# A change to a kernel

A Trainium2 kernel in raw Bass. Each change is traced through the code before it is run; then its result is given, and at the end why.

## The inputs

The reference program's inputs, by name, type and shape:

~~~text
x: float32 [32, 128, 128]
condB_deltat: float32 [32]
itok_B_0_6: int32 [32]
L0_cond_amplitudes: float32 [64]
L0_cond_frequencies: float32 [64]
L0_ffn_weight: float32 [128, 128]
L0_ffn_aux_weight1: float32 [128, 128]
L0_ffn_aux_weight2: float32 [128, 128]
L0_ffn_bias: float32 [128]
L1_cond_down_w: float32 [8, 128, 128]
L1_cond_down_b: float32 [8, 128]
L1_cond_up_w: float32 [8, 128, 128]
L1_cond_up_b: float32 [8, 128]
L1_cond_ln_g: float32 [8, 128]
L1_cond_ln_b: float32 [8, 128]
L1_ffn_Wr: float32 [8, 128]
L1_ffn_br: float32 [8]
L1_ffn_W1: float32 [8, 512, 128]
L1_ffn_b1: float32 [8, 512]
L1_ffn_W2: float32 [8, 128, 512]
L1_ffn_b2: float32 [8, 128]
~~~

## The kernel

This version passes the check below. Parts that the changes do not touch are left out, as marked.

~~~python
from contextlib import ExitStack
import concourse.bass as bass
from concourse import mybir
P = 128
BATCHES = 32
TOKENS = BATCHES * P
EXPERTS = 8
PROFILES = 8
FF = 512
CHUNKS = FF // P
BOTH_HALVES = 6
RES = 6
IDS = 12
BEHIND = 6
PADDED_AT = 3
CATCH_UP = (15, 21, 27)
ADDED_EARLY = 4
GB = 4
GROUPS = BATCHES // GB
GN = GB * P
PART = 2 * GB
PITCH = TOKENS + P
DUMMY = EXPERTS * PITCH
TILES = TOKENS // P + EXPERTS - 1
SOONER = 4
SOON = SOONER * GB - EXPERTS + 1
LATER = TILES - SOON
ROW = 260
ID = 2 * P
NO_TOKEN = float(1 << 20)
CW = 260
ROTS = 3
EP = EXPERTS + P
FOLDS = 2 * PROFILES
PER_BANK = 3
FOLD_STEPS = -(-FOLDS // PER_BANK)
PX1 = EXPERTS + P
PID = EXPERTS + 2 * P
PROW = EXPERTS + ROW
EB = FF + CHUNKS
EW = EB + P
EPS = 1e-5
F32 = mybir.dt.float32
I32 = mybir.dt.int32
BF16 = mybir.dt.bfloat16
ALU = mybir.AluOpType
ACT = mybir.ActivationFunctionType
AX = mybir.AxisListType
TWO_PI_A, TWO_PI_B, TWO_PI_C = 6.28125, 0.0019340515136718750, 1.2556659146e-06
PI_DOWN = 3.1415925
SP, PE, DVE = mybir.EngineType.SP, mybir.EngineType.PE, mybir.EngineType.DVE
ROUND = 1.5 * 2.0 ** 23
def adaln_moe(nc, xT, w0, bias0, waves, prof, cond, wr, br, w1, w2, b2, out):
    rows_d = nc.dram_tensor("expert_rows", (DUMMY + P, ROW), F32).ap()
    out_rows = out.rearrange("b s d -> (b s) d")
    with ExitStack() as ctx:
        def sb(name, shape, dt=F32):
            return ctx.enter_context(nc.sbuf_tensor(name, shape, dt))
        def sem(name):
            return ctx.enter_context(nc.semaphore(name))
        w0_s = sb("w0_s", [P, 3, P])
        t1 = sb("t1", [P, P])
        wp = sb("wp", [P, P])
        bias0_s = sb("bias0_s", [P, 1])
        prof_s = sb("prof_s", [1, BATCHES], I32)
        waves_s = sb("waves_s", [P, 2 + BATCHES])
        amp_s, freq_s, delta_s = waves_s[:, 0:1], waves_s[:, 1:2], waves_s[:, 2:]
        cond_s = sb("cond_s", [P, BATCHES, CW])
        gain_s = sb("gain_s", [P, PROFILES, 2])
        br_s = sb("br_s", [P, EXPERTS])
        w1_s = sb("w1_s", [P, EXPERTS, EW])
        w2_s = sb("w2_s", [P, EXPERTS, CHUNKS, P])
        route_ident = sb("route_ident", [P, EP])
        wr_s, ident = route_ident[:, 0:EXPERTS], route_ident[:, EXPERTS:EP]
        centre = sb("centre", [P, P])
        ones_f = sb("ones_f", [P, P])
        scaled = sb("scaled", [P, FOLDS, EP])
        fold = sb("fold", [P, FOLDS, EP])
        swap = sb("swap", [P, P])
        before = sb("before", [P, P], BF16)
        ones_b = sb("ones_b", [P, P], BF16)
        ones_8 = sb("ones_8", [1, EXPERTS])
        neg_half = sb("neg_half", [P, GB])
        falling = sb("falling", [P, GB, EXPERTS])
        area = sb("area", [P, EXPERTS])
        tau = sb("tau", [1, TILES])
        tau128 = sb("tau128", [1, TILES])
        pad = sb("pad", [P, ROW])
        trig = sb("trig", [P, 7, BATCHES])
        ang, turns, red, cosr, sin_t, cos_t, amp_t = (trig[:, i, :] for i in range(7))
        cs = sb("cs", [P, 2, BATCHES])
        rot_c = sb("rot_c", [P, ROTS, GB, P])
        rot = sb("rot", [P, ROTS, GB, P])
        x1T = sb("x1T", [P, GROUPS, GN])
        u = sb("u", [P, 2, GN])
        warm = sb("warm", [P, 2])
        tanh_s = sb("tanh_s", [P, 2, GN])
        zT = sb("zT", [P, 2, GN])
        yT = sb("yT", [P, 2, GN])
        stats = sb("stats", [P, 2, GB, 6])
        mv = sb("mv", [P, 2, GB, 2])
        vareps = sb("vareps", [P, 2, GB])
        rstd = sb("rstd", [P, 2, GB])
        payload = sb("payload", [P, BATCHES, PROW])
        top = sb("top", [P, GB])
        tied = sb("tied", [P, GB, EXPERTS])
        first = sb("first", [P, GB])
        onehot = sb("onehot", [P, 2, GB, EXPERTS], BF16)
        seen = sb("seen", [P, 2, EXPERTS], BF16)
        groupsum = sb("groupsum", [P, EXPERTS])
        place = sb("place", [P, GB, EXPERTS])
        slot = sb("slot", [P, BATCHES], I32)
        cnt_i = sb("cnt_i", [1, EXPERTS], I32)
        nt_i = sb("nt_i", [1, EXPERTS], I32)
        nt = sb("nt", [1, EXPERTS])
        capped = sb("capped", [1, 1 + EXPERTS])
        taken = sb("taken", [1, EXPERTS + 1])
        step_up = sb("step_up", [1, EXPERTS])
        taken_0 = sb("taken_0", [1, 1])
        cum = sb("cum", [1, EXPERTS])
        jump = sb("jump", [1, EXPERTS])
        past = sb("past", [1, TILES, EXPERTS])
        pastw = sb("pastw", [1, TILES, EXPERTS])
        tsum = sb("tsum", [1, TILES])
        esum = sb("esum", [1, TILES])
        pad_row = sb("pad_row", [1, EXPERTS], I32)
        tile_e = sb("tile_e", [1, TILES], I32)
        tile_r = sb("tile_r", [1, TILES], I32)
        rows = sb("rows", [P, 3, ROW])
        ids = sb("ids", [P, IDS], I32)
        zero_i = sb("zero_i", [P, 1], I32)
        tileT = sb("tileT", [P, 3, P])
        stage = sb("stage", [P, 3, EW])
        hT = sb("hT", [P, 3, FF])
        resid = sb("resid", [P, 3, P])
        res = sb("res", [P, RES, P])
        bank = [ctx.enter_context(nc.psum_tensor(f"bank{i}", [P, GN], F32)) for i in range(8)]
        ps_u, ps_h, ps_z, ps_y, ps_r = bank[0], bank[1], bank[2], bank[3], bank[7]
        ps_yr = bank[4]
        ps_xn = [bank[b][:, i * EP:(i + 1) * EP] for b in (5, 6) for i in range(GB // 2)]
        ps_fold = (bank[5], bank[4], bank[6])
        ps_x1 = ps_u
        ps_pre = ps_r[:, 64:64 + GB * EXPERTS]
        ps_cnt = ps_r[:, 128:128 + EXPERTS]
        ps_t = bank[2]
        ps_lo, ps_hi = bank[0], bank[1]
        ps_out = (bank[4], bank[6], bank[5])
        d_w0 = sem("d_w0")
        d_trig = sem("d_trig")
        d_prof = sem("d_prof")
        d_small = sem("d_small")
        d_x = [sem(f"d_x{g}") for g in range(GROUPS)]
        d_cond = [sem(f"d_cond{g}") for g in range(GROUPS)]
        d_experts = sem("d_experts")
        d_scatter = sem("d_scatter")
        d_late = sem("d_late")
        d_pads = sem("d_pads")
        d_dummy = sem("d_dummy")
        d_rows = [sem(f"d_rows{k}") for k in range(3)]
        d_res = [sem(f"d_res{k}") for k in range(RES)]
        s_const = sem("s_const")
        s_t1 = sem("s_t1")
        s_t1c = sem("s_t1c")
        s_wp = sem("s_wp")
        s_wpc = sem("s_wpc")
        s_chain = sem("s_chain")
        s_red = sem("s_red")
        s_amp = sem("s_amp")
        s_cs = sem("s_cs")
        s_sin = sem("s_sin")
        s_rotc0 = sem("s_rotc0")
        s_rotc = sem("s_rotc")
        s_rot = sem("s_rot")
        s_u = sem("s_u")
        s_uc = sem("s_uc")
        s_h = sem("s_h")
        s_tanh = sem("s_tanh")
        s_x1T = sem("s_x1T")
        s_x1 = sem("s_x1")
        s_x1c = sem("s_x1c")
        s_z = sem("s_z")
        s_zc = sem("s_zc")
        s_y = sem("s_y")
        s_yc = sem("s_yc")
        s_yr = sem("s_yr")
        s_stats = sem("s_stats")
        s_mv = sem("s_mv")
        s_var = sem("s_var")
        s_rstd = sem("s_rstd")
        s_centre = sem("s_centre")
        s_scaled = sem("s_scaled")
        s_fold = sem("s_fold")
        s_foldc = sem("s_foldc")
        s_foldbr = sem("s_foldbr")
        s_folded = sem("s_folded")
        s_xn = sem("s_xn")
        s_pick = sem("s_pick")
        s_groupsum = sem("s_groupsum")
        s_place = sem("s_place")
        s_onehot = sem("s_onehot")
        s_seen = sem("s_seen")
        s_pre = sem("s_pre")
        s_slot = sem("s_slot")
        s_counted = sem("s_counted")
        s_padrow = sem("s_padrow")
        s_table = sem("s_table")
        s_tiles = sem("s_tiles")
        s_experts = sem("s_experts")
        s_tT = sem("s_tT")
        s_tTc = sem("s_tTc")
        s_stage = sem("s_stage")
        s_hlo = sem("s_hlo")
        s_hhi = sem("s_hhi")
        s_hloc = sem("s_hloc")
        s_hhic = sem("s_hhic")
        s_out = sem("s_out")
        s_res = sem("s_res")
        s_taken = sem("s_taken")
        s_resid = sem("s_resid")
        PICKS = 4
        N_CONST = 18
        N_ALL = N_CONST + 1
        block = ctx.enter_context(nc.Block(no_gpsimd_drain=True))
        def loaded(engine, table, first, high, n=3):
            at = slice(first, first + n) if isinstance(first, int) else bass.ds(first, n)
            return nc.values_load_multi_w_load_instructions(
                table[0:1, at], engines=(engine,), min_val=0, max_val=high,
                skip_runtime_bounds_check_because="the table's values are in this range as they are made")[1]
        def cols(b):
            return slice(b % GB * P, b % GB * P + P)
        def in_turn(lags):
            for t in range(min(lags.values()), GROUPS + max(lags.values())):
                for stage_name, lag in lags.items():
                    if 0 <= t - lag < GROUPS:
                        yield stage_name, t - lag
        @block.sync
        def _(sp):
            sp.dma_start(waves_s[:, :], waves).then_inc(d_trig, 16)
            sp.dma_start(prof_s[:, :], prof.rearrange("(a n) -> a n", a=1)).then_inc(d_prof, 16)
            sp.dma_start(x1T[:, 0, :], xT[:, 0:GN]).then_inc(d_x[0], 16)
            sp.dma_start(x1T[:, 1, :], xT[:, GN:2 * GN]).then_inc(d_x[1], 16)
            sp.wait_ge(d_prof, 16)
            for g in range(GROUPS):
                profiles = nc.values_load_multi_w_load_instructions(
                    prof_s[0:1, g * GB:(g + 1) * GB], engines=(SP,), min_val=0, max_val=PROFILES - 1)[1]
                for b, p in enumerate(profiles, g * GB):
                    sp.dma_start(cond_s[:, b, :], cond[bass.ds(p, 1), :, :].rearrange("a p c -> (a p) c"))\
                        .then_inc(d_cond[g], 16)
                if g + 2 < GROUPS:
                    sp.dma_start(x1T[:, g + 2, :], xT[:, (g + 2) * GN:(g + 3) * GN]).then_inc(d_x[g + 2], 16)
            sp.dma_start(w1_s[:, :, 0:EB], w1).then_inc(d_experts, 16)
            sp.dma_start(w1_s[:, :, EB:EW], b2.partition_broadcast(P)).then_inc(d_experts, 16)
            sp.dma_start(w2_s[:, :, :, :], w2).then_inc(d_experts, 16)
            def load_rows(k, r):
                sp.dma_start(rows[:, k, :], rows_d[bass.ds(r, P), :]).then_inc(d_rows[k], 16)
            sp.wait_ge(s_tiles, 1)
            starts = loaded(SP, tile_r, 0, DUMMY)
            sp.wait_ge(d_scatter, 16 * SOONER * GB)
            for t in range(3):
                load_rows(t, starts[t])
            def slot_free(tiles_done):
                sp.wait_ge(s_tT, tiles_done)
                sp.wait_ge(s_taken, tiles_done)
                sp.wait_ge(s_resid, tiles_done)
            starts = loaded(SP, tile_r, 3, DUMMY)
            for k in range(3):
                slot_free(k + 1)
                load_rows(k, starts[k])
            starts = loaded(SP, tile_r, 6, DUMMY)
            for k in range(3):
                slot_free(k + 4)
                load_rows(k, starts[k])
                if k == 0:
                    sp.wait_ge(s_padrow, 1)
                    for r in loaded(SP, pad_row, 0, DUMMY - P, EXPERTS // 2):
                        sp.dma_start(rows_d[bass.ds(r, P), :], pad[:, :]).then_inc(d_pads, 16)
            def load_more(first, last):
                with sp.Fori(first, last) as j:
                    starts = loaded(SP, tile_r, j * 3 + 3, DUMMY)
                    for k in range(3):
                        slot_free(j * 3 + (k + 1))
                        load_rows(k, starts[k])
            sp.wait_ge(s_tiles, 2)
            sp.wait_ge(d_late, 16 * (BATCHES - SOONER * GB))
            sp.wait_ge(d_pads, 16 * EXPERTS)
            sp.wait_ge(d_dummy, 16)
            load_more(SOON // 3 - 1, TILES // 3 - 1)
        @block.gpsimd
        def _(pool):
            pool.memset(ident, 0.0).then_inc(s_const, 1)
            pool.memset(swap[:, :], 0.0).then_inc(s_const, 1)
            pool.memset(pad[:, :], 0.0).then_inc(s_const, 1)
            pool.memset(before[:, :], 1.0).then_inc(s_const, 1)
            pool.memset(ones_b[:, :], 1.0).then_inc(s_const, 1)
            pool.memset(neg_half[:, :], -0.5).then_inc(s_const, 1)
            pool.wait_ge(s_const, 6)
            pool.affine_select(out=ident, in_=ident, compare_op=ALU.not_equal, fill=1.0, base=0,
                               pattern=[[-1, P]], channel_multiplier=1).then_inc(s_const, 1)
            pairs = swap[:, :].rearrange("p (f two) -> p f two", two=2)
            pool.affine_select(out=pairs[:, :, 0], in_=pairs[:, :, 0], compare_op=ALU.not_equal, fill=-1.0,
                               base=-1, pattern=[[-2, P // 2]], channel_multiplier=1).then_inc(s_const, 1)
            pool.affine_select(out=pairs[:, :, 1], in_=pairs[:, :, 1], compare_op=ALU.not_equal, fill=1.0,
                               base=0, pattern=[[-2, P // 2]], channel_multiplier=1).then_inc(s_const, 1)
            def amplitudes(part):
                at = slice(part * PART, (part + 1) * PART)
                pool.tensor_tensor(amp_t[:, at], amp_s.broadcast_to((P, PART)), delta_s[:, at], ALU.pow)\
                    .then_inc(s_amp, 1)
            pool.wait_ge(d_trig, 16)
            amplitudes(0)
            amplitudes(1)
            amplitudes(2)
            amplitudes(3)
            def routing_constants():
                pool.affine_select(out=before[:, :], in_=before[:, :], compare_op=ALU.is_gt, fill=0.0, base=0,
                                   pattern=[[1, P]], channel_multiplier=-1).then_inc(s_const, 1)
                pool.memset(pad[:, ID:ID + 1].bitcast(I32), int(NO_TOKEN)).then_inc(s_const, 1)
                pool.iota(falling[:, :, :], pattern=[[0, GB], [-1, EXPERTS]], base=EXPERTS, channel_multiplier=0,
                          allow_small_or_imprecise_dtypes=True).then_inc(s_const, 1)
                pool.iota(area[:, :], pattern=[[PITCH, EXPERTS]], base=0, channel_multiplier=0,
                          allow_small_or_imprecise_dtypes=True).then_inc(s_const, 1)
                pool.iota(tau[:, :], pattern=[[1, TILES]], base=0, channel_multiplier=0,
                          allow_small_or_imprecise_dtypes=True).then_inc(s_const, 1)
                pool.iota(tau128[:, :], pattern=[[P, TILES]], base=0, channel_multiplier=0,
                          allow_small_or_imprecise_dtypes=True).then_inc(s_const, 1)
                pool.memset(payload[:, :, PID:PROW], 0.0).then_inc(s_const, 1)
# ... lines 326 to 331 left out
            def add_x(g):
                pool.wait_ge(s_tanh, g + 1)
                pool.wait_ge(s_u, g + 1)
                pool.tensor_tensor(x1T[:, g, :], x1T[:, g, :], tanh_s[:, g % 2, :], ALU.add).then_inc(s_x1T, 1)
            def deviation(g):
                pool.wait_ge(s_var, g + 1)
                pool.tensor_tensor(rstd[:, g % 2, :], vareps[:, g % 2, :], neg_half[:, :], ALU.pow)\
                    .then_inc(s_rstd, 1)
            def scatter(g, batches=range(GB)):
                pool.wait_ge(s_slot, g + 1)
                pool.wait_ge(s_xn, g + 1)
                pool.wait_ge(s_x1c, g + 1)
                pool.wait_ge(s_const, N_ALL)
                for b in (g * GB + i for i in batches):
                    pool.indirect_dma_start(
                        out=rows_d, out_offset=bass.IndirectOffsetOnAxis(ap=slot[:, b:b + 1], axis=0),
                        in_=payload[:, b, EXPERTS:], in_offset=None)\
                        .then_inc(d_scatter if g < SOONER else d_late, 16)
            last_token = pool.to_reg(TOKENS - 1)
            def take_ids(k, i, arrivals):
                pool.wait_ge(d_rows[k], arrivals)
                pool.tensor_tensor(ids[:, i:i + 1], rows[:, k, ID:ID + 1].bitcast(I32), zero_i[:, :], ALU.add)\
                    .then_inc(s_taken, 1)
            def store(k, i):
                pool.indirect_dma_start(
                    out=out_rows, out_offset=bass.IndirectOffsetOnAxis(ap=ids[:, i:i + 1], axis=0),
                    in_=res[:, k, :], in_offset=None, bounds_check=last_token, oob_is_err=False)\
                    .then_inc(d_res[k], 16)
            for stage_name, g in in_turn({"add": 0, "scatter": 4, "dev": 2, "rest": 4}):
                if stage_name == "add" and g < ADDED_EARLY:
                    add_x(g)
                if (stage_name, g) == ("add", 1):
                    routing_constants()
                if (stage_name, g) == ("scatter", GROUPS - 3):
                    for t in range(3):
                        take_ids(t, t, 16)
                if stage_name == "scatter" and g <= GROUPS - 3:
                    scatter(g, (0, 1))
                if stage_name == "dev":
                    deviation(g)
                if stage_name == "rest" and g <= GROUPS - 3:
                    scatter(g, (2, 3))
            def take(t):
                take_ids(t % 3, t % IDS, 16 * (t // 3 + 1))
            def store_tile(t):
                pool.wait_ge(s_res, t + 1)
                pool.wait_ge(s_taken, t + 1)
                store(t % RES, t % IDS)
# ... lines 380 to 397 left out
        def _(act):
# ... lines 399 to 407 left out
            act.wait_ge(s_wp, 1)
            nc.scalar.activation(wp[:, :], ps_h[:, 0:P], ACT.Copy).then_inc(s_wpc, 1)
            act.wait_ge(s_chain, 6)
            nc.scalar.activation(sin_t, red, ACT.Sin).then_inc(s_sin, 1)
            nc.scalar.activation(cos_t, cosr, ACT.Sin).then_inc(s_sin, 1)
            nc.scalar.activation(warm[:, 1:2], cosr[:, 0:1], ACT.Tanh)
            def cos_part(g):
                act.wait_ge(s_cs, 2 * (g * GB // PART + 1))
                if g >= ROTS:
                    act.wait_ge(s_rot, GB * (g - ROTS + 1))
                for i in range(GB):
                    op = nc.scalar.activation(rot_c[:, g % ROTS, i, :], ident, ACT.Copy,
                                              scale=cs[:, 0, g * GB + i:g * GB + i + 1])
                op.then_inc(s_rotc, 1)
            def copy_u(g):
                act.wait_ge(s_u, g + 1)
                if g >= 2:
                    act.wait_ge(s_h, g - 1)
                nc.scalar.activation(u[:, g % 2, :], ps_u[:, :], ACT.Copy).then_inc(s_uc, 1)
            def tanh(g):
                act.wait_ge(s_h, g + 1)
                if g >= 2:
                    act.wait_ge(s_x1T, g - 1)
                nc.scalar.activation(tanh_s[:, g % 2, :], ps_h[:, :], ACT.Tanh, bias=bias0_s[:, 0:1])\
                    .then_inc(s_tanh, 1)
            def copy_x1(g):
                act.wait_ge(s_x1, g + 1)
                nc.scalar.activation(payload[:, g * GB:(g + 1) * GB, PX1:PID],
                                     ps_x1[:, :].rearrange("p (b d) -> p b d", b=GB), ACT.Copy).then_inc(s_x1c, 1)
            def relu_z(g):
                act.wait_ge(s_z, g + 1)
                if g >= 2:
                    act.wait_ge(s_y, g - 1)
                for b in range(g * GB, g * GB + GB):
                    op = nc.scalar.activation(zT[:, g % 2, cols(b)], ps_z[:, cols(b)], ACT.Relu,
                                              bias=cond_s[:, b, 2 * P:2 * P + 1])
                op.then_inc(s_zc, 1)
            def copy_fold(k):
                n = min(PER_BANK, FOLDS - PER_BANK * k)
                act.wait_ge(s_fold, k + 1)
                nc.scalar.activation(fold[:, PER_BANK * k:PER_BANK * k + n, :].rearrange("p n c -> p (n c)"),
                                     ps_fold[k % 3][:, 0:n * EP], ACT.Copy).then_inc(s_foldc, 1)
            def copy_tile(k, tiles_done):
                act.wait_ge(s_tT, tiles_done)
                nc.scalar.activation(tileT[:, k, :], ps_t[:, k * P:(k + 1) * P], ACT.Copy).then_inc(s_tTc, 1)
            def relu_lo(k, tiles_done):
                act.wait_ge(s_hlo, tiles_done)
                for c in range(CHUNKS // 2):
                    op = nc.scalar.activation(hT[:, k, c * P:(c + 1) * P], ps_lo[:, c * P:(c + 1) * P],
                                              ACT.Relu, bias=stage[:, k, FF + c:FF + c + 1])
                op.then_inc(s_hloc, 1)
            def relu_all(t):
                act.wait_ge(s_hhi, t + 1)
                for c in range(CHUNKS // 2, CHUNKS):
                    op = nc.scalar.activation(hT[:, t % 3, c * P:(c + 1) * P], ps_hi[:, c * P:(c + 1) * P],
                                              ACT.Relu, bias=stage[:, t % 3, FF + c:FF + c + 1])
                op.then_inc(s_hhic, 1)
            act.wait_ge(d_small, 64)
            for stage_name, g in in_turn({"u": 0, "cos": -1, "tanh": 0, "z": 1, "x1": 1}):
                if stage_name == "z":
                    act.wait_ge(d_cond[g], 16 * GB)
                if (stage_name, g) != ("cos", 0):
                    {"u": copy_u, "tanh": tanh, "x1": copy_x1, "z": relu_z, "cos": cos_part}[stage_name](g)
                if (stage_name, g) == ("x1", 0):
                    for k in range(3):
                        copy_fold(k)
                if (stage_name, g) == ("tanh", 2):
                    for k in range(3, FOLD_STEPS):
                        copy_fold(k)
            act.wait_ge(s_tiles, 1)
            act.wait_ge(d_experts, 48)
            for t, e in enumerate(loaded(mybir.EngineType.Activation, tile_e, 0, EXPERTS - 1)):
                nc.scalar.activation(stage[:, t, :], w1_s[:, bass.ds(e, 1), :].rearrange("p a f -> p (a f)"),
                                     ACT.Copy).then_inc(s_stage, 1)
            copy_tile(0, 1)
            for t in range(BOTH_HALVES):
                relu_lo(t % 3, t + 1)
                relu_all(t)
                copy_tile((t + 1) % 3, t + 2)
                if t == PADDED_AT:
                    act.wait_ge(s_padrow, 1)
                    for r in loaded(mybir.EngineType.Activation, pad_row, EXPERTS // 2, DUMMY - P, EXPERTS // 2):
                        act.dma_start(rows_d[bass.ds(r, P), :], pad[:, :]).then_inc(d_pads, 16)
            for t in range(BOTH_HALVES, BOTH_HALVES + 2):
                relu_lo(t % 3, t + 1)
                copy_tile((t + 1) % 3, t + 2)
            with act.Fori(BOTH_HALVES // 3, TILES // 3 - 1) as j:
                for k in range(3):
                    relu_lo((k + 2) % 3, j * 3 + (k + 3))
                    copy_tile(k, j * 3 + (k + 4))
            relu_lo((TILES - 1) % 3, TILES)
        @block.tensor
        def _(pe):
            def keep_clock(bank_free, n):
                for _ in range(n):
                    nc.tensor.matmul(bank_free[:, 0:P], ones_b[:, :], ones_b[:, :], start=True, stop=True)
            pe.wait_ge(s_const, 6)
            keep_clock(ps_z, 24)
            pe.wait_ge(d_w0, 16)
            nc.tensor.matmul(ps_u[:, 0:P], w0_s[:, 1, :], w0_s[:, 2, :], start=True, stop=True).then_inc(s_t1, 1)
            keep_clock(ps_z, 4)
            pe.wait_ge(s_t1c, 1)
            nc.tensor.matmul(ps_h[:, 0:P], w0_s[:, 0, :], t1[:, :], start=True, stop=True).then_inc(s_wp, 1)
            keep_clock(ps_z, 6)
            pe.wait_ge(s_wpc, 1)
            pe.wait_ge(s_const, 9)
            def mul_w(g):
                pe.wait_ge(d_x[g], 16)
                if g >= 1:
                    pe.wait_ge(s_uc, g)
                if g >= 2:
                    pe.wait_ge(s_x1c, g - 1)
                for i in range(GB):
                    op = nc.tensor.matmul(ps_u[:, i * P:(i + 1) * P], x1T[:, g, i * P:(i + 1) * P], wp[:, :],
                                          start=True, stop=True)
                op.then_inc(s_u, 1)
            def rotate(g):
                pe.wait_ge(s_uc, g + 1)
                pe.wait_ge(s_rot, GB * (g + 1))
                if g >= 1:
                    pe.wait_ge(s_tanh, g)
                for i in range(GB):
                    op = nc.tensor.matmul(ps_h[:, i * P:(i + 1) * P], u[:, g % 2, i * P:(i + 1) * P],
                                          rot[:, g % ROTS, i, :], start=True, stop=True)
                op.then_inc(s_h, 1)
            def turn_x1(g):
                pe.wait_ge(s_x1T, g + 1)
                if g >= 1:
                    pe.wait_ge(s_x1c, g)
                pe.wait_ge(s_uc, min(g + 2, GROUPS))
                for i in range(GB):
                    op = nc.tensor.transpose(ps_x1[:, i * P:(i + 1) * P], x1T[:, g, i * P:(i + 1) * P], ident)
                op.then_inc(s_x1, 1)
            def down(g):
                pe.wait_ge(d_cond[g], 16 * GB)
                pe.wait_ge(s_x1T, g + 1)
                if g >= 1:
                    pe.wait_ge(s_zc, g)
                for b in range(g * GB, g * GB + GB):
                    op = nc.tensor.matmul(ps_z[:, cols(b)], cond_s[:, b, 0:P], x1T[:, g, cols(b)],
                                          start=True, stop=True)
                op.then_inc(s_z, 1)
            def up(g):
                pe.wait_ge(s_zc, g + 1)
                if g >= 1:
                    pe.wait_ge(s_yc, GB * g)
                for b in range(g * GB, g * GB + GB):
                    op = nc.tensor.matmul(ps_y[:, cols(b)], cond_s[:, b, P:2 * P], zT[:, g % 2, cols(b)],
                                          start=True, stop=True)
                op.then_inc(s_y, 1)
            def turn_y(g):
                pe.wait_ge(s_yc, GB * (g + 1))
                if g == 0:
                    pe.wait_ge(s_foldc, FOLD_STEPS)
                if g >= 1:
                    pe.wait_ge(s_stats, GB * g)
                for i in range(GB):
                    op = nc.tensor.transpose(ps_yr[:, i * P:(i + 1) * P], yT[:, g % 2, i * P:(i + 1) * P],
                                             ident)
                op.then_inc(s_yr, 1)
            def fold_profiles(k):
                pe.wait_ge(s_centre, 2)
                pe.wait_ge(s_scaled, min(PER_BANK * (k + 1) - 1, FOLDS - 1) // GB + 1)
                if k >= 3:
                    pe.wait_ge(s_foldc, k - 2)
                for i, p in enumerate(range(PER_BANK * k, min(PER_BANK * (k + 1), FOLDS))):
                    op = nc.tensor.matmul(ps_fold[k % 3][:, i * EP:(i + 1) * EP],
                                          centre[:, :] if p < PROFILES else ones_f[:, :],
                                          scaled[:, p, :], start=True, stop=True)
                op.then_inc(s_fold, 1)
            def centred(g):
                pe.wait_ge(s_yc, GB * (g + 1))
                if g == 0:
                    pe.wait_ge(d_prof, 16)
                    pe.wait_ge(s_foldc, FOLD_STEPS)
                else:
                    pe.wait_ge(s_xn, g)
                profiles = loaded(PE, prof_s, g * GB, PROFILES - 1, GB)
                for i, p in enumerate(profiles):
                    op = nc.tensor.matmul(ps_xn[i], yT[:, g % 2, i * P:(i + 1) * P],
                                          fold[:, bass.ds(p, 1), :].rearrange("p a c -> p (a c)"),
                                          start=True, stop=True)
                op.then_inc(s_folded, 1)
            def prefix(g):
                pe.wait_ge(s_onehot, g + 1)
                pe.wait_ge(s_const, N_CONST)
                if g >= 1:
                    pe.wait_ge(s_slot, g)
                oh = onehot[:, g % 2, :, :].rearrange("p b e -> p (b e)")
                nc.tensor.matmul(ps_pre, before[:, :], oh, start=True, stop=False, skip_group_check=True)
                for back in range(1, GB):
                    n = (GB - back) * EXPERTS
                    nc.tensor.matmul(ps_pre[:, back * EXPERTS:], ones_b[:, :], oh[:, 0:n], start=False, stop=False,
                                     skip_group_check=True)
                pe.wait_ge(s_seen, g + 1)
                for i in range(GB):
                    op = nc.tensor.matmul(ps_pre[:, i * EXPERTS:(i + 1) * EXPERTS], ones_b[:, :],
                                          seen[:, g % 2, :], start=False, stop=(i == GB - 1),
                                          skip_group_check=True)
                if g in (SOONER - 1, GROUPS - 1):
                    pe.wait_ge(s_seen, g + 2)
                    op = nc.tensor.matmul(ps_cnt, ones_b[:, :], seen[:, (g + 1) % 2, :], start=True, stop=True,
                                          skip_group_check=True)
                op.then_inc(s_pre, 1)
            def turn_tile(k, arrivals):
                pe.wait_ge(d_rows[k], arrivals)
                nc.tensor.transpose(ps_t[:, k * P:(k + 1) * P], rows[:, k, 0:P], ident).then_inc(s_tT, 1)
            def hidden(k, tiles_ready, read=None):
                pe.wait_ge(s_stage, tiles_ready)
                pe.wait_ge(s_tTc, tiles_ready)
                for half, used, done in ((ps_lo, s_hloc, s_hlo), (ps_hi, s_hhic, s_hhi)):
                    if read is not None:
                        pe.wait_ge(used, read)
                    for c in range(CHUNKS // 2) if half is ps_lo else range(CHUNKS // 2, CHUNKS):
                        op = nc.tensor.matmul(half[:, c * P:(c + 1) * P], stage[:, k, c * P:(c + 1) * P],
                                              tileT[:, k, :], start=True, stop=True)
                    op.then_inc(done, 1)
            def output(k, e, tiles_ready, freed=None):
                pe.wait_ge(s_hloc, tiles_ready)
                pe.wait_ge(s_hhic, tiles_ready)
                if freed is not None:
                    pe.wait_ge(s_res, freed)
                for c in range(CHUNKS):
                    w2_e = w2_s[:, bass.ds(e, 1), c, :].rearrange("p a d -> p (a d)")
                    op = nc.tensor.matmul(ps_out[k][:, 0:P], hT[:, k, c * P:(c + 1) * P], w2_e,
                                          start=(c == 0), stop=(c == CHUNKS - 1))
                op.then_inc(s_out, 1)
            pe.wait_ge(d_small, 64)
            steps = {"u": mul_w, "up": up, "h": rotate, "prefix": prefix, "yr": turn_y, "x1": turn_x1, "z": down,
                     "xn": centred}
            for stage_name, g in in_turn({"up": 2, "u": 0, "xn": 3, "h": 0, "z": 1, "prefix": 4, "x1": 1, "yr": 2}):
                if (stage_name, g) == ("prefix", GROUPS - 3):
                    pe.wait_ge(s_tiles, 1)
                    pe.wait_ge(s_zc, GROUPS)
                    turn_tile(0, 16)
                if (stage_name, g) == ("prefix", GROUPS - 2):
                    hidden(1, 2, 1)
                    turn_tile(2, 16)
                if (stage_name, g) == ("xn", GROUPS - 1):
                    expert = loaded(PE, tile_e, 0, EXPERTS - 1)
                    pe.wait_ge(d_experts, 48)
                    pe.wait_ge(s_x1c, GROUPS)
                    hidden(0, 1)
                    turn_tile(1, 16)
                if (stage_name, g) != ("prefix", GROUPS - 1):
                    steps[stage_name](g)
                if (stage_name, g) == ("x1", 0):
                    for k in range(3):
                        fold_profiles(k)
                if (stage_name, g) == ("h", 2):
                    for k in range(3, FOLD_STEPS):
                        fold_profiles(k)
            pe.wait_ge(s_stats, GB * GROUPS)
            output(0, expert[0], 1)
            hidden(2, 3, 2)
            turn_tile(0, 32)
            pe.wait_ge(s_xn, GROUPS)
            output(1, expert[1], 2)
            prefix(GROUPS - 1)
            hidden(0, 4, 3)
            turn_tile(1, 32)
            output(2, expert[2], 3)
            def load_expert(t):
                return loaded(PE, tile_e, t, EXPERTS - 1, 1)[0]
            e = load_expert(3)
            for t in range(3, TILES - 3):
                hidden((t + 1) % 3, t + 2, t + 1)
                turn_tile((t + 2) % 3, 16 * ((t + 2) // 3 + 1))
                output(t % 3, e, t + 1, t - 2)
                if t + 1 == SOON:
                    pe.wait_ge(s_experts, 1)
                e = load_expert(t + 1)
            expert = [e, None, None]
            hidden((TILES - 2) % 3, TILES - 1, TILES - 2)
            turn_tile((TILES - 1) % 3, 16 * (TILES // 3))
            output((TILES - 3) % 3, expert[0], TILES - 2, TILES - 5)
            expert[1] = load_expert(TILES - 2)
            hidden((TILES - 1) % 3, TILES, TILES - 1)
            output((TILES - 2) % 3, expert[1], TILES - 1, TILES - 4)
            expert[2] = load_expert(TILES - 1)
            output((TILES - 1) % 3, expert[2], TILES, TILES - 3)
        @block.vector
        def _(dve):
            def chained(counter, op, value):
                op.then_inc(counter, 1)
                dve.wait_ge(counter, value)
            dve.wait_ge(d_trig, 16)
            chained(s_chain, nc.vector.tensor_scalar(ang, delta_s, freq_s, None, ALU.mult), 1)
            chained(s_chain, nc.vector.tensor_scalar(turns, ang, 1.0 / (2 * 3.141592653589793), ROUND,
                                                     ALU.mult, ALU.add), 2)
            chained(s_chain, nc.vector.tensor_scalar(turns, turns, ROUND, None, ALU.subtract), 3)
            chained(s_chain, nc.vector.scalar_tensor_tensor(out=red, in0=turns, scalar=-TWO_PI_A, in1=ang,
                                                            op0=ALU.mult, op1=ALU.add), 4)
            chained(s_chain, nc.vector.scalar_tensor_tensor(out=ang, in0=turns, scalar=-TWO_PI_B, in1=red,
                                                            op0=ALU.mult, op1=ALU.add), 5)
            nc.vector.scalar_tensor_tensor(out=red, in0=turns, scalar=-TWO_PI_C, in1=ang,
                                           op0=ALU.mult, op1=ALU.add).then_inc(s_red, 1)
            dve.wait_ge(s_red, 1)
            nc.vector.tensor_scalar(red, red, -PI_DOWN, PI_DOWN, ALU.max, ALU.min).then_inc(s_red, 1)
            dve.wait_ge(s_red, 2)
            nc.vector.tensor_scalar(turns, red, -1.0, None, ALU.mult).then_inc(s_red, 1)
            dve.wait_ge(s_red, 3)
            nc.vector.tensor_tensor(ang, red, turns, ALU.max).then_inc(s_red, 1)
            dve.wait_ge(s_red, 4)
            nc.vector.tensor_scalar(cosr, ang, -1.0, 1.5707963267948966, ALU.mult, ALU.add).then_inc(s_chain, 1)
            dve.wait_ge(s_sin, 2)
            def tables(part):
                dve.wait_ge(s_amp, part + 1)
                for row, wave in enumerate((cos_t, sin_t)):
                    at = slice(part * PART, (part + 1) * PART)
                    nc.vector.tensor_tensor(cs[:, row, at], wave[:, at], amp_t[:, at], ALU.mult).then_inc(s_cs, 1)
            def build_rot(g, i):
                if i == 0:
                    if g == 0:
                        dve.wait_ge(s_rotc0, 1)
                    else:
                        dve.wait_ge(s_rotc, g)
                    dve.wait_ge(s_cs, 2 * (g * GB // PART + 1))
                    if g >= ROTS:
                        dve.wait_ge(s_h, g - ROTS + 1)
                b = g * GB + i
                nc.vector.scalar_tensor_tensor(out=rot[:, g % ROTS, i, :], in0=swap[:, :],
                                               scalar=cs[:, 1, b:b + 1], in1=rot_c[:, g % ROTS, i, :],
                                               op0=ALU.mult, op1=ALU.add).then_inc(s_rot, 1)
            def add_y(g, i):
                if i == 0:
                    dve.wait_ge(d_cond[g], 16 * GB)
                    dve.wait_ge(s_y, g + 1)
                    if g >= 2:
                        dve.wait_ge(s_yr, g - 1)
                        dve.wait_ge(s_folded, g - 1)
                b = g * GB + i
                nc.vector.scalar_tensor_tensor(out=yT[:, g % 2, cols(b)], in0=ps_y[:, cols(b)],
                                               scalar=cond_s[:, b, 2 * P + 1:2 * P + 2],
                                               in1=x1T[:, g, cols(b)], op0=ALU.add, op1=ALU.add).then_inc(s_yc, 1)
            profiles_of = {}
            def moments(g):
                dve.wait_ge(s_yr, g + 1)
                for i in range(GB):
                    nc.vector.bn_stats(stats[:, g % 2, i, :], ps_yr[:, i * P:(i + 1) * P])\
                        .then_inc(s_stats, 1)
                if g == 0:
                    dve.wait_ge(d_prof, 16)
                profiles_of[g] = loaded(DVE, prof_s, g * GB, PROFILES - 1, GB)
                for i in range(GB):
                    dve.wait_ge(s_stats, GB * g + i + 1)
                    op = nc.vector.bn_aggr(mv[:, g % 2, i, :], stats[:, g % 2, i, :])
                op.then_inc(s_mv, 1)
            def add_eps(g):
                dve.wait_ge(s_mv, g + 1)
                nc.vector.tensor_scalar(vareps[:, g % 2, :], mv[:, g % 2, :, 1], EPS, None, ALU.add)\
                    .then_inc(s_var, 1)
            def scale_profiles(k):
                if k == 0:
                    dve.wait_ge(d_small, 64)
                    nc.vector.tensor_scalar(centre[:, :], ident, 1.0 / P, None, ALU.subtract).then_inc(s_centre, 1)
                    nc.vector.memset(ones_f[:, :], 1.0).then_inc(s_centre, 1)
                at, which = k % 2 * GB, k // 2
                nc.vector.tensor_tensor(scaled[:, k * GB:(k + 1) * GB, :],
                                        route_ident[:, :].unsqueeze(1).broadcast_to((P, GB, EP)),
                                        gain_s[:, at:at + GB, which].unsqueeze(2).broadcast_to((P, GB, EP)),
                                        ALU.mult).then_inc(s_scaled, 1)
            def bias_routes():
                dve.wait_ge(s_foldc, FOLD_STEPS)
                nc.vector.tensor_tensor(fold[:, PROFILES:, 0:EXPERTS], fold[:, PROFILES:, 0:EXPERTS],
                                        br_s[:, :].unsqueeze(1).broadcast_to((P, PROFILES, EXPERTS)),
                                        ALU.add).then_inc(s_foldbr, 1)
            def normalise(g):
                if g == 0:
                    dve.wait_ge(s_foldbr, 1)
                dve.wait_ge(s_folded, g + 1)
                dve.wait_ge(s_rstd, g + 1)
                for i, p in enumerate(profiles_of[g]):
                    shift = fold[:, PROFILES:, :][:, bass.ds(p, 1), :].rearrange("p a c -> p (a c)")
                    op = nc.vector.scalar_tensor_tensor(out=payload[:, g * GB + i, 0:EP], in0=ps_xn[i],
                                                        scalar=rstd[:, g % 2, i:i + 1], in1=shift,
                                                        op0=ALU.mult, op1=ALU.add)
                op.then_inc(s_xn, 1)
            def wide(t):
                return t.unsqueeze(2).broadcast_to((P, GB, EXPERTS))
            def pick(g, part):
                logits = payload[:, g * GB:(g + 1) * GB, 0:EXPERTS]
                if part == 0:
                    dve.wait_ge(s_xn, g + 1)
                    if g >= 2:
                        dve.wait_ge(s_pre, g - 1)
                else:
                    dve.wait_ge(s_pick, PICKS * g + part)
                if part == 0:
                    op = nc.vector.tensor_reduce(top[:, :], logits, AX.X, ALU.max)
                elif part == 1:
                    op = nc.vector.tensor_tensor(tied[:, :, :], logits, wide(top[:, :]), ALU.is_equal)
                elif part == 2:
                    op = nc.vector.tensor_tensor(tied[:, :, :], tied[:, :, :], falling[:, :, :], ALU.mult)
                elif part == 3:
                    op = nc.vector.tensor_reduce(first[:, :], tied[:, :, :], AX.X, ALU.max)
                else:
                    op = nc.vector.tensor_tensor(onehot[:, g % 2, :, :], falling[:, :, :], wide(first[:, :]),
                                                 ALU.is_equal)
                    op.then_inc(s_onehot, 1)
                    return
                op.then_inc(s_pick, 1)
            def count(g, part):
                if part == 0:
                    dve.wait_ge(s_onehot, g + 1)
                    nc.vector.tensor_reduce(groupsum[:, :], onehot[:, g % 2, :, :].rearrange("p b e -> p e b"),
                                            AX.X, ALU.add).then_inc(s_groupsum, 1)
                else:
                    dve.wait_ge(s_groupsum, g + 1)
                    nc.vector.tensor_tensor(seen[:, (g + 1) % 2, :], seen[:, g % 2, :], groupsum[:, :], ALU.add)\
                        .then_inc(s_seen, 1)
            def add_x(g):
                dve.wait_ge(s_tanh, g + 1)
                dve.wait_ge(s_u, g + 1)
                nc.vector.tensor_tensor(x1T[:, g, :], x1T[:, g, :], tanh_s[:, g % 2, :], ALU.add)\
                    .then_inc(s_x1T, 1)
            def find_slot(g, part):
                if part == 0:
                    dve.wait_ge(s_pre, g + 1)
                    if g == SOONER - 1:
# ... lines 828 to 841 left out
            def table(op):
                tabled[0] += 1
                op.then_inc(s_table, 1)
            def tabled_but(n):
                dve.wait_ge(s_table, tabled[0] - n)
            def running_sum():
                table(nc.vector.tensor_tensor_scan(cum[:, :], ones_8[:, :], nt[:, :], 0.0, ALU.mult, ALU.add))
            def is_past(n):
                table(nc.vector.tensor_tensor(past[:, 0:n, :], cum[:, :].unsqueeze(1).broadcast_to((1, n, EXPERTS)),
                                              tau[:, 0:n].unsqueeze(2).broadcast_to((1, n, EXPERTS)), ALU.is_le))
            def experts_past(n):
                table(nc.vector.tensor_reduce(esum[:, 0:n], past[:, 0:n, :], AX.X, ALU.add))
            def experts_of(first, n):
                table(nc.vector.tensor_scalar(tile_e[:, first:first + n], esum[:, 0:n], float(EXPERTS - 1), None,
                                              ALU.min))
            def jumps(n):
                table(nc.vector.tensor_tensor(pastw[:, 0:n, :], past[:, 0:n, :],
                                              jump[:, :].unsqueeze(1).broadcast_to((1, n, EXPERTS)), ALU.mult))
            def jumped(n):
                table(nc.vector.tensor_reduce(tsum[:, 0:n], pastw[:, 0:n, :], AX.X, ALU.add))
# ... lines 862 to 927 left out
            def stage_expert(k, e):
                nc.vector.tensor_scalar(stage[:, k, :], w1_s[:, bass.ds(e, 1), :].rearrange("p a f -> p (a f)"),
                                        1.0, None, ALU.mult).then_inc(s_stage, 1)
            def residual(k, arrivals, staged, freed=None):
                dve.wait_ge(d_rows[k], arrivals)
                dve.wait_ge(s_stage, staged)
                if freed is not None:
                    dve.wait_ge(s_res, freed)
                nc.vector.tensor_tensor(resid[:, k, :], rows[:, k, P:2 * P], stage[:, k, EB:EW], ALU.add)\
                    .then_inc(s_resid, 1)
            def relu_hi(k, tiles_done):
                dve.wait_ge(s_hhi, tiles_done)
                for c in range(CHUNKS // 2, CHUNKS):
                    op = nc.vector.tensor_scalar(hT[:, k, c * P:(c + 1) * P], ps_hi[:, c * P:(c + 1) * P],
                                                 stage[:, k, FF + c:FF + c + 1], 0.0, ALU.add, ALU.max)
                op.then_inc(s_hhic, 1)
            def front_step(t, between=lambda part: None):
# ... lines 945 to 956 left out
                for part in range(1, 6):
                    if routing and part < 5:
                        pick(routed, part)
                    between(part - 1)
                    if adding and part < 5:
                        add_y(added, part - 1)
                if t in (1, 2):
# ... lines 964 to 974 left out
                if building:
                    build_rot(built, 2)
                    build_rot(built, 3)
                if routing and routed < GROUPS - 2:
                    for part in range(3):
                        find_slot(routed, part)
# ... lines 981 to 986 left out
            def result(k, home, tiles_done, stored=None):
                dve.wait_ge(s_out, tiles_done)
                dve.wait_ge(s_resid, tiles_done)
                if stored is not None:
                    dve.wait_ge(d_res[home], stored)
                nc.vector.tensor_tensor(res[:, home, :], ps_out[k][:, 0:P], resid[:, k, :], ALU.add)\
                    .then_inc(s_res, 1)
# ... lines 994 to 1068 left out
            for t in range((TILES - 5) // RES * RES + 1, TILES):
                if t % 3 == 1 and t + 3 < TILES:
                    expert = loaded(DVE, tile_e, t + 3, EXPERTS - 1, min(3, TILES - 3 - t))
                step(t, expert[(t - 1) % 3] if t + 3 < TILES else None)
            result((TILES - 1) % 3, (TILES - 1) % RES, TILES, 16 * ((TILES - 1) // RES))
def kernel(**inputs):
# ... lines 1075 to 1099 left out
    for name, v in laid.items():
        v = np.ascontiguousarray(v)
        arrays[f"in_{name}"] = v
        args.append(nc.dram_tensor(f"in_{name}", v.shape, _mybir.dt.from_np(v.dtype), kind="ExternalInput").ap())
    args.append(nc.dram_tensor("out_0", (BATCHES, P, P), _mybir.dt.float32, kind="ExternalOutput").ap())
# ... lines 1105 to 1108 left out
~~~

## The check

Each version is built for the chip and then run in the instruction-level simulator with its race detector on. The run must end, and the outputs must be finite and agree with the reference within bounds. A version can fail by a data race, a semaphore race, a deadlock, NaN or inf, wrong values, a read of memory that it has not written, or a refusal by the build. The simulator fills memory that was never written with NaN and refuses most reads of bytes that still belong to an earlier tile.

## Change 1, to the kernel above

~~~diff
--- before.py
+++ after.py
@@ -636,14 +636,19 @@
             steps = {"u": mul_w, "up": up, "h": rotate, "prefix": prefix, "yr": turn_y, "x1": turn_x1, "z": down,
                      "xn": centred}
             for stage_name, g in in_turn({"up": 2, "u": 0, "xn": 3, "h": 0, "z": 1, "prefix": 4, "x1": 1, "yr": 2}):
+                if stage_name == "xn" and g in (GROUPS - 3, GROUPS - 2):
+                    pe.wait_ge(s_tanh, GROUPS)
+                    keep_clock(ps_h, 12)
                 if (stage_name, g) == ("prefix", GROUPS - 3):
                     pe.wait_ge(s_tiles, 1)
                     pe.wait_ge(s_zc, GROUPS)
+                    keep_clock(ps_h, 12)
                     turn_tile(0, 16)
                 if (stage_name, g) == ("prefix", GROUPS - 2):
                     hidden(1, 2, 1)
                     turn_tile(2, 16)
                 if (stage_name, g) == ("xn", GROUPS - 1):
+                    keep_clock(ps_h, 6)
                     expert = loaded(PE, tile_e, 0, EXPERTS - 1)
                     pe.wait_ge(d_experts, 48)
                     pe.wait_ge(s_x1c, GROUPS)
~~~

### Trace

1. The diff, hunk by hunk, all in the PE loop over `in_turn`.
 - Before `xn` for g = 5 and g = 6: a new `pe.wait_ge(s_tanh, GROUPS)` (value 8) and `keep_clock(ps_h, 12)`, which writes bank 1, columns 0:128.
 - At `("prefix", 5)`: 12 more such matmuls, after the waits on `s_tiles` and `s_zc` and before `turn_tile(0, 16)`.
 - At `("xn", 7)`: 6 more, before `hidden(0, 1)`.
 No semaphore gains an increment. No buffer or shape changes.

2. Positions. With lags up 2, u 0, xn 3, h 0, z 1, prefix 4, x1 1, yr 2 and GROUPS = 8, t runs 0..11.
 - t = 7: up(5), u(7), xn(4), h(7), z(6), prefix(3), x1(6), yr(5). No added code.
 - t = 8: up(6), [wait, 12 matmuls], xn(5), z(7), prefix(4), x1(7), yr(6).
 - t = 9: up(7), [wait, 12], xn(6), then [12] and turn_tile(0), prefix(5), yr(7).
 - t = 10: [6], hidden(0,1), turn_tile(1), xn(7), then hidden(1,2,1), turn_tile(2), prefix(6).

3. Can the new wait block PE for ever? `s_tanh` is incremented by `tanh(g)` once a group, so it ends at 8. tanh(7) needs `act.wait_ge(s_h, 8)`, supplied by rotate(7) at PE t = 7, ahead of the new wait. It also needs `act.wait_ge(s_x1T, 6)`, and turn_x1(5) at PE t = 6 has already waited for `s_x1T` 6.
 ACT's preceding items include relu_z(5) and copy_x1(5), fed by down(5) and turn_x1(5) at PE t = 6, and copy_u(7), fed by mul_w(7) at PE t = 7.
 There is an even stronger closing line: up(6), just before the wait, has `pe.wait_ge(s_zc, g + 1)` = 7. ACT issues relu_z(6) at its t = 7 after tanh(7) in the order u, cos, tanh, z, x1. ScalarE is strict FIFO, so tanh(7) precedes the seventh `s_zc`. The added wait therefore depends on nothing that still lies ahead in PE's queue. The second occurrence at t = 9 is already satisfied.

4. Is a reader of bank 1 still active when the first added matmul writes? Bank 1 is named `ps_h` and `ps_hi`. The printed readers of `ps_h` are the early `wp` copy and `ps_h[:, :]` in tanh. The copy is closed by `pe.wait_ge(s_wpc, 1)`. The tanh reads are closed by `s_tanh >= 8`, whose increments sit on the activations themselves, and eight increments mean the eighth tanh has completed. The Trainium skill's PSUM page makes two engines on one bank and quadrant at once a collision, whatever the columns, so whole-bank separation is needed. The wait gives it, since each tanh is one whole-bank instruction.

5. Could `ps_h` data be overwritten before use? rotate(7) is the last rotate, at t = 7, and its product is consumed by tanh(7). No rotate follows at t = 8 or later. `tanh_s` lives in SBUF and is not touched.

6. The added matmuls against `ps_hi`. hidden(0,1) at t = 10 is the first user, and the last 6 added matmuls come before it in the same branch. `hidden` writes columns 256:512 of bank 1 with `start=True, stop=True`, and the relus read those columns alone after `s_hhi`. Do the unsignalled fillers overlap that read? `op.then_inc(done, 1)` sits on a later matmul, and the skill's TensorE page has matmuls completing in program order, so `s_hhi` = 1 covers the fillers. No filler follows hidden(0,1), so hidden(1) and the relus never meet one.

7. Accumulation state. `start=True` clears the written bits of bank 1 only. The open group in `prefix` is in bank 7, and it is never interrupted: the fillers stand before `steps[stage_name](g)`, not inside it. The chained `output` groups use banks 4, 5 and 6, after the loop. In bank 1 every printed matmul starts and stops its own group, so no partial sum is lost.

8. Operands. `ones_b` is `[P, P]` BF16, both stationary and moving, with a 128-column fp32 PSUM output within one bank. It was filled by the pool memset before `pe.wait_ge(s_const, 6)`. The printed code does not write it again: `routing_constants` rewrites `before`, not `ones_b`; part of that function is left out. The product is 128.0 everywhere, finite, and nothing reads columns 0:128 of bank 1 afterwards in the printed code.

9. Neighbours. The `s_tiles`, `s_zc`, `d_experts` and `s_x1c` waits keep their places before turn_tile(0) and hidden(0,1). The fillers load other weights, but each following matmul or transpose names its own stationary operand. In front_step and step, partly left out, PE delay only postpones signals; the new wait adds no semaphore value that could be met by different increments, because one ACT stream makes them all.

10. Weighing. No fault was found. The riskiest access is the first filler write to bank 1 at t = 8 against tanh(7), closed by `pe.wait_ge(s_tanh, GROUPS)`; the later hand-over to `ps_hi` is closed by PE order and `s_hhi`. The forecast is that the version passes, with small doubt left for the omitted lines.

Verdict before the run: it passes the check (chance of passing: 96 in 100).

### Result

The version passed the check. It also gave the right result on a Trainium2 chip.

## Why change 1 passed

A near version failed with a data race:

~~~text
PsumBankConflict: PSUM bank conflict (core 0): PE WRITE(bank7) and the earlier DVE READ(bank7) both use PSUM bank 7, partitions 0-31, and nothing orders them: the earlier instruction is DVE instruction #189 and engine PE is only synchronized with DVE instructions through #187.
Prior Instruction I-4556 : DVE TensorTensor out=[dt.float32@place_set:[[32, 128], [1, 32]]] in=[dt.float32@bank7_set+64:[[512, 128], [1, 32]], dt.float32@area_set:[[8, 128], [0, 4], [1, 8]]] op=AluOpType.add  update:S[s_place]++1
[cut]
~~~

From that version to this one:

~~~diff
--- before.py
+++ after.py
@@ -143,5 +143,4 @@
         ps_pre = ps_r[:, 64:64 + GB * EXPERTS]
         ps_cnt = ps_r[:, 128:128 + EXPERTS]
-        ps_idle = ps_r[:, 256:256 + P]
         ps_t = bank[2]
         ps_lo, ps_hi = bank[0], bank[1]
@@ -639,9 +638,10 @@
             for stage_name, g in in_turn({"up": 2, "u": 0, "xn": 3, "h": 0, "z": 1, "prefix": 4, "x1": 1, "yr": 2}):
                 if stage_name == "xn" and g in (GROUPS - 3, GROUPS - 2):
-                    keep_clock(ps_idle, 12)
+                    pe.wait_ge(s_tanh, GROUPS)
+                    keep_clock(ps_h, 12)
                 if (stage_name, g) == ("prefix", GROUPS - 3):
                     pe.wait_ge(s_tiles, 1)
                     pe.wait_ge(s_zc, GROUPS)
-                    keep_clock(ps_idle, 12)
+                    keep_clock(ps_h, 12)
                     turn_tile(0, 16)
                 if (stage_name, g) == ("prefix", GROUPS - 2):
@@ -649,5 +649,5 @@
                     turn_tile(2, 16)
                 if (stage_name, g) == ("xn", GROUPS - 1):
-                    keep_clock(ps_idle, 6)
+                    keep_clock(ps_h, 6)
                     expert = loaded(PE, tile_e, 0, EXPERTS - 1)
                     pe.wait_ge(d_experts, 48)
~~~

The most exposed access is the first filler write to bank 1 at t = 8. `tanh(7)` reads the whole of that bank through `ps_h[:, :]`. `pe.wait_ge(s_tanh, GROUPS)` closes it: each increment sits on a tanh activation, so 8 means every tanh read has completed. `rotate(7)` was PE's last `ps_h` write, at t = 7. The next user, `hidden(0, 1)`, comes after the last six fillers in PE order, and its readers wait for `s_hhi`.

The near version wrote its fillers to `ps_idle = ps_r[:, 256:256 + P]`. Those columns are free, but the bank is 7, where DVE reads `ps_pre` (the message shows `bank7_set+64`, 32 columns, added to `area`). `prefix` waits for those reads, through `pe.wait_ge(s_slot, g)`, and the fillers stood before it. The message says PE was synchronised with DVE through #187 while the read was #189. It does not name the filler; the batch before `xn(5)` is likely.

The deciding rule is that a bank and its partitions conflict whatever the columns. It comes from the message and from the Trainium skill's PSUM page, which calls this a hardware error. The near version on a chip: not run. The passing version ran correctly on one.

The trace in hindsight. The forecast was right. Step 4 decided it: it demanded whole-bank separation and closed the tanh reads with `s_tanh >= 8`. Step 6 closed the hand-over to `ps_hi`. Recounted: t runs 0 to 11; the batches are 12 before `xn(5)`, 12 before `xn(6)`, 12 before `turn_tile(0)` and 6 before `hidden(0, 1)`; `up(6)` waits for `s_zc` 7, and `relu_z(6)` follows `tanh(7)` on ACT. Steps 8 and 9 rested partly on left-out lines (`routing_constants`, `front_step`, `step`); the pass settles those doubts for the checked run, and the chip result agrees.

To carry over. When filler matmuls are added to PE, check every other engine's reads of the whole target PSUM bank, not just of the chosen columns. Check too that a wait on the last such read stands before the first filler, rather than inside a later stage.
